# Shorter row-statistics chain on GpSimd, reordered k/v projection with split waits, and last-chunk stores shared between two DMA queues

A Trainium2 kernel in raw Bass, reviewed for correctness before it was run.

## The reference

~~~python
import numpy as np
import jax
import jax.numpy as jnp
def _softmax(x, axis=-1):
    return jax.nn.softmax(x, axis=axis)
def _gelu(x):
    return jax.nn.gelu(x, approximate=True)
def _silu(x):
    return jax.nn.silu(x)
def _sigmoid(x):
    return jax.nn.sigmoid(x)
def _layernorm(x, axis=-1, eps=1e-05):
    m = jnp.mean(x, axis=axis, keepdims=True)
    v = jnp.var(x, axis=axis, keepdims=True)
    return (x - m) / jnp.sqrt(v + eps)
def _scatter_add(tgt, idx, src, axis=0):
    return tgt.at[idx].add(src)
def _segment_sum(src, seg, n):
    return jax.ops.segment_sum(src, seg, n)
kernel_name = 'mk_recurrent_d1_jaxref_r2_b293b9'
def setup_inputs(seed: int=0):
    np.random.seed(seed)
    _w = jnp.asarray
    def _L0_attn_setup():
        import jax, jax.numpy as jnp
        import numpy as np
        HIDDEN = 512
        MEM = 128
        DECAY = 0.99
        def _reference_tuple_inner(x, Wq, Wk, Wv, Wo, gate, M0):
            b = x.shape[0]
            q = jnp.einsum('bsh,mh->bsm', x, Wq)
            k = jnp.einsum('bsh,mh->bsm', x, Wk)
            v = jnp.einsum('bsh,mh->bsm', x, Wv)
            qT = jnp.swapaxes(q, 0, 1)
            kT = jnp.swapaxes(k, 0, 1)
            vT = jnp.swapaxes(v, 0, 1)
            def step(M, qkv):
                q_t, k_t, v_t = qkv
                r_t = q_t @ M.T
                outer = v_t.T @ k_t / b
                M_new = DECAY * M + outer
                return (M_new, r_t)
            _, rT = jax.lax.scan(step, M0, (qT, kT, vT))
            retrieved = jnp.swapaxes(rT, 0, 1)
            output = jnp.einsum('bsm,hm->bsh', retrieved, Wo)
            gate_value = jax.nn.sigmoid(gate)
            return (output * gate_value, gate_value)
        key = jax.random.key(seed)
        ks = jax.random.split(key, 6)
        x = jax.random.normal(ks[0], (4, 2048, HIDDEN), dtype=jnp.float32)
        scale = 0.02
        Wq = jax.random.normal(ks[1], (MEM, HIDDEN), dtype=jnp.float32) * scale
        Wk = jax.random.normal(ks[2], (MEM, HIDDEN), dtype=jnp.float32) * scale
        Wv = jax.random.normal(ks[3], (MEM, HIDDEN), dtype=jnp.float32) * scale
        Wo = jax.random.normal(ks[4], (HIDDEN, MEM), dtype=jnp.float32) * scale
        gate = jnp.zeros((1,), dtype=jnp.float32)
        M0 = jnp.zeros((MEM, MEM), dtype=jnp.float32)
        return {'x': x, 'Wq': Wq, 'Wk': Wk, 'Wv': Wv, 'Wo': Wo, 'gate': gate, 'M0': M0}
    _L0_attn_in = _L0_attn_setup()
    def _L0_ffn_setup():
        import jax, jax.numpy as jnp
        import numpy as np
        B, S, H, F, G = (8, 1024, 512, 2048, 128)
        EPS = 1e-05
        def _dequant(q, scales, g):
            K, N = q.shape
            w = (q.astype(jnp.float32) - 128.0).reshape(K // g, g, N) * scales[:, None, :]
            return w.reshape(K, N)
        key = jax.random.key(seed)
        ks = jax.random.split(key, 8)
        x = jax.random.normal(ks[0], (B, S, H), dtype=jnp.float32)
        ln_gamma = jnp.ones((H,), jnp.float32)
        ln_beta = jnp.zeros((H,), jnp.float32)
        fc1_q = jax.random.randint(ks[1], (H, F), 0, 128, dtype=jnp.int32)
        fc2_q = jax.random.randint(ks[2], (F, H), 0, 128, dtype=jnp.int32)
        fc1_scales = jax.random.uniform(ks[3], (H // G, F), jnp.float32) * 0.02 + 0.001
        fc2_scales = jax.random.uniform(ks[4], (F // G, H), jnp.float32) * 0.02 + 0.001
        fc1_bias = jax.random.normal(ks[5], (F,), jnp.float32) * 0.02
        fc2_bias = jax.random.normal(ks[6], (H,), jnp.float32) * 0.02
        return {'x': x, 'ln_gamma': ln_gamma, 'ln_beta': ln_beta, 'fc1_q': fc1_q, 'fc1_scales': fc1_scales, 'fc1_bias': fc1_bias, 'fc2_q': fc2_q, 'fc2_scales': fc2_scales, 'fc2_bias': fc2_bias}
    _L0_ffn_in = _L0_ffn_setup()
    _d = {'L0_attn_x': _L0_attn_in['x'], 'L0_attn_Wq': _L0_attn_in['Wq'], 'L0_attn_Wk': _L0_attn_in['Wk'], 'L0_attn_Wv': _L0_attn_in['Wv'], 'L0_attn_Wo': _L0_attn_in['Wo'], 'L0_attn_gate': _L0_attn_in['gate'], 'L0_attn_M0': _L0_attn_in['M0'], 'L0_ffn_ln_gamma': _L0_ffn_in['ln_gamma'], 'L0_ffn_ln_beta': _L0_ffn_in['ln_beta'], 'L0_ffn_fc1_q': _L0_ffn_in['fc1_q'], 'L0_ffn_fc1_scales': _L0_ffn_in['fc1_scales'], 'L0_ffn_fc1_bias': _L0_ffn_in['fc1_bias'], 'L0_ffn_fc2_q': _L0_ffn_in['fc2_q'], 'L0_ffn_fc2_scales': _L0_ffn_in['fc2_scales'], 'L0_ffn_fc2_bias': _L0_ffn_in['fc2_bias']}
    _x0 = _d['L0_attn_x']
    _d['L0_attn_x'] = jax.random.normal(jax.random.fold_in(jax.random.key(seed), 1), (4, 2048, 512), dtype=_x0.dtype)
    del _x0
    return _d
def reference(L0_attn_x, L0_attn_Wq, L0_attn_Wk, L0_attn_Wv, L0_attn_Wo, L0_attn_gate, L0_attn_M0, L0_ffn_ln_gamma, L0_ffn_ln_beta, L0_ffn_fc1_q, L0_ffn_fc1_scales, L0_ffn_fc1_bias, L0_ffn_fc2_q, L0_ffn_fc2_scales, L0_ffn_fc2_bias):
    def _L0_attn_ref(x, Wq, Wk, Wv, Wo, gate, M0):
        import jax, jax.numpy as jnp
        import numpy as np
        HIDDEN = 512
        MEM = 128
        DECAY = 0.99
        def _reference_tuple_inner(x, Wq, Wk, Wv, Wo, gate, M0):
            b = x.shape[0]
            q = jnp.einsum('bsh,mh->bsm', x, Wq)
            k = jnp.einsum('bsh,mh->bsm', x, Wk)
            v = jnp.einsum('bsh,mh->bsm', x, Wv)
            qT = jnp.swapaxes(q, 0, 1)
            kT = jnp.swapaxes(k, 0, 1)
            vT = jnp.swapaxes(v, 0, 1)
            def step(M, qkv):
                q_t, k_t, v_t = qkv
                r_t = q_t @ M.T
                outer = v_t.T @ k_t / b
                M_new = DECAY * M + outer
                return (M_new, r_t)
            _, rT = jax.lax.scan(step, M0, (qT, kT, vT))
            retrieved = jnp.swapaxes(rT, 0, 1)
            output = jnp.einsum('bsm,hm->bsh', retrieved, Wo)
            gate_value = jax.nn.sigmoid(gate)
            return (output * gate_value, gate_value)
        return _reference_tuple_inner(x, Wq, Wk, Wv, Wo, gate, M0)[0]
    def _L0_ffn_ref(x, ln_gamma, ln_beta, fc1_q, fc1_scales, fc1_bias, fc2_q, fc2_scales, fc2_bias):
        import jax, jax.numpy as jnp
        import numpy as np
        B, S, H, F, G = (8, 1024, 512, 2048, 128)
        EPS = 1e-05
        def _dequant(q, scales, g):
            K, N = q.shape
            w = (q.astype(jnp.float32) - 128.0).reshape(K // g, g, N) * scales[:, None, :]
            return w.reshape(K, N)
        residual = x
        mu = jnp.mean(x, axis=-1, keepdims=True)
        var = jnp.mean(jnp.square(x - mu), axis=-1, keepdims=True)
        h = (x - mu) * jax.lax.rsqrt(var + EPS) * ln_gamma + ln_beta
        hf = h.reshape(-1, H)
        w1 = _dequant(fc1_q, fc1_scales, G)
        y = hf @ w1 + fc1_bias
        y = jax.nn.silu(y)
        w2 = _dequant(fc2_q, fc2_scales, G)
        z = y @ w2 + fc2_bias
        return residual + 0.5 * z.reshape(residual.shape)
    x = L0_attn_x
    xn = _layernorm(x, axis=-1)
    s = _L0_attn_ref(xn, L0_attn_Wq, L0_attn_Wk, L0_attn_Wv, L0_attn_Wo, L0_attn_gate, L0_attn_M0)
    g = _silu(_L0_ffn_ref(xn, L0_ffn_ln_gamma, L0_ffn_ln_beta, L0_ffn_fc1_q, L0_ffn_fc1_scales, L0_ffn_fc1_bias, L0_ffn_fc2_q, L0_ffn_fc2_scales, L0_ffn_fc2_bias))
    x = x + s * g
    return x
_drawn_inputs = setup_inputs
def setup_inputs(seed=0):
    import zlib
    import numpy as np
    out = dict(_drawn_inputs(seed))
    spreads = {'L0_attn_M0': (0.0, 0.1), 'L0_ffn_ln_gamma': (1.0, 0.2), 'L0_ffn_ln_beta': (0.0, 0.1)}
    factors = {}
    for name, (base, spread) in spreads.items():
        noise = np.random.default_rng([zlib.crc32(name.encode()), seed]).standard_normal(out[name].shape)
        drawn = base * np.exp(spread * noise) if base else spread * noise
        out[name] = jnp.asarray(drawn.astype(out[name].dtype))
    for name, factor in factors.items():
        out[name] = (out[name] * factor).astype(out[name].dtype)
    return out
~~~

## The kernel before

This version passed the check below.

Parts that the change does not touch are left out, as marked.

~~~python
from contextlib import ExitStack
import numpy as np
import concourse.bass as bass
from concourse import mybir
F32 = mybir.dt.float32
F16 = mybir.dt.float16
I32 = mybir.dt.int32
ALU = mybir.AluOpType
ACT = mybir.ActivationFunctionType
AX = mybir.AxisListType
P = 128
EPS = 1e-5
DECAY = float(np.float32(0.99))
ZERO_POINT = 128.0
G_SCALE = 1024.0
TOP = 2.0 ** 14
ROW_STEPS = 12
TINY = 1e-30
EXACT_Q = 1920.0
SCALE_FLOOR = 2.0 ** -60
STEPS = 64
LAG = 3
Y_RING = 6
S_RING = 5
KC, FB, NT = 4, 16, 4
TILE_AT, JOB_AT = (1, 13, 25, 37), (0, 4, 7, 11, 14)
TURN_AT = (52, 54, 57, 60)
Q_AT = 3
Q_LAG, K_LAG, V_LAG, KT_LAG, R_LAG, S_LAG, GHIGH_LAG, HFULL_LAG = 1, 1, 2, 1, 1, 1, 1, 2
GATE_AT = (17, 19, 21, 29)
STATS_AT, MOMENTS_AT = (0, 1, 2, 3), (5, 6)
FIRST_STATS_AT, FIRST_MOMENTS_AT = (18, 20, 22, 24), (26, 27)
MASK_LAG, MEM_LAG, GLOW_LAG, YHIGH_LAG, YLOW_LAG = 1, 1, 3, 1, 2
HSPLIT_LAG = 3
NORMALISE_AT = (36, 38, 40, 42)
PREPARE_AT, ROWS_AT, FIRST_ROWS_AT = (0, 3, 15, 18), 7, 28
LAST_PREPARE_AT = (44, 46, 48, 50)
ADD_AT, OUT_AT = (13, 14, 17, 20), (18, 22, 26, 30)
# ... lines 39 to 42 left out
Z_AT = 4 * LAG + 4 * (FB - 1) - STEPS
LAST_SUM_AT, LAST_GATE_AT = (tuple(Z_AT + i + n for i in range(NT)) for n in (0, 1))
LAST_OUT_AT = (Z_AT + 2, Z_AT + 4, Z_AT + 5, Z_AT + 6)
TAIL_STEPS = 36
SIDE = {Q_AT: ("q", 0)}
for _i in range(NT):
    for _n, _job in enumerate(("kv", "kt", "scores", "read", "wo")):
        SIDE[TILE_AT[_i] + JOB_AT[_n]] = (_job, _i)
    SIDE[TURN_AT[_i]] = ("turn", _i)
def build(nc, x, wqkv, wo, gate, m0, q1, q2, b2, params, out):
    B, S, H = x.shape
    M = m0.shape[0]
    F = q1.shape[1]
    TAU = P // B
    T = NT * P
    STEPS_T = NT * TAU
    NCH = S // STEPS_T
    QKV = 3 * M
    DECAY_TILE = DECAY ** TAU
    assert H == KC * P and F == FB * P and M == P
    NJ = NCH * FB
    SLOTS = NCH * STEPS + TAIL_STEPS
    def side_job(G):
        c, e = divmod(G, STEPS)
        if G < 0 or e not in SIDE:
            return None
        job, i = SIDE[e]
        c += 1 if job == "turn" else 0
        return (job, c, i) if c < NCH and not (job == "turn" and c == 0) else None
    def job_behind(G, lag, kind):
# ... lines 73 to 94 left out
    JOBS = [(G, side_job(G)) for G in range(SLOTS) if side_job(G)]
    JOB_BANK = {G: n % 2 for n, (G, _) in enumerate(JOBS)}
    JOB_BEFORE = {G: JOBS[n - 2][1] if n >= 2 else None for n, (G, _) in enumerate(JOBS)}
# ... lines 98 to 101 left out
    with ctx:
        def sb(name, shape, dt):
            return ctx.enter_context(nc.sbuf_tensor(name, shape, dt))
        def sem(name):
            return ctx.enter_context(nc.semaphore(name))
        ratio2_dram = nc.dram_tensor("ratio2_dram", [FB, H], F32).ap()
# ... lines 108 to 162 left out
        EPS_AT, MINUS_HALF, HALF, G_SCALE_AT, MINUS_ONE = range(5)
        row_const = sb("row_const", [P, 5, NT], F32)
        xt = sb("xt", [P, NT, H], F32)
        x_again = sb("x_again", [P, NT, H], F32)
        g_rows = sb("g_rows", [P, NT, H], F32)
        s_rows = sb("s_rows", [P, S_RING, H], F32)
        g_hi = sb("g_hi", [P, KC, T], F16)
        g_lo = sb("g_lo", [P, KC, T], F16)
        h_full = sb("h_full", [P, 2, T], F32)
        h_split = sb("h_split", [P, 2, 2, KC, T], F16)
# ... lines 173 to 175 left out
        y_hi, y_lo = y_split[:, 0], y_split[:, 1]
        z_rows = sb("z_rows", [P, NT, H], F32)
        xz = sb("xz", [P, 2, H], F32)
        kv = sb("kv", [P, 2, 2 * M], F32)
# ... lines 180 to 185 left out
        q1_in_sb = [v.rearrange("p (k n) -> p k n", k=KC) for v in
                    (y_split[:].rearrange("p s j n -> p (s j n)").bitcast(I32)[:, 0:KC * T],
                     h_split[:, 1].rearrange("p s k n -> p (s k n)").bitcast(I32),
                     z_rows[:].rearrange("p j n -> p (j n)").bitcast(I32),
                     x_again[:].rearrange("p j n -> p (j n)").bitcast(I32))]
        wqkv_in = s_rows[:, S_RING - 3:S_RING].rearrange("p i h -> p (i h)").rearrange("p (k n) -> p k n", k=KC)
        stat6 = sb("stat6", [P, NT, 6], F32)
        mv = sb("mv", [P, 2, NT, 2], F32)
        row_z = sb("row_z", [P, 3, 2, NT], F32)
        rs = row_z[:, :, 0, :]
        nmr = row_z[:, :, 1, :]
        gs = sb("gs", [P, 2, NT], F32)
        g_shift = sb("g_shift", [P, 2, NT], F32)
        v2 = sb("v2", [P, 4, NT], F32)
        row_c = sb("row_c", [P, 2, 3, NT], F32)
        blk = [ctx.enter_context(nc.psum_tensor(f"blk{n}", [P, T], F32)) for n in range(2)]
        blk2 = ctx.enter_context(nc.psum_tensor("blk2", [P, NT, H], F32))
        side = [ctx.enter_context(nc.psum_tensor(f"side{n}", [P, T], F32)) for n in range(2)]
        first_turn_bank = [blk2[:, k, :] for k in range(KC)]
        top_bank = [side[0], side[1], side[0], blk2[:, 0, :]]
        par_in, wq_in, wo_in, m_in, gate_in = (
            sem(n) for n in ("par_in", "wq_in", "wo_in", "m_in", "gate_in"))
        q1_in = [sem(f"q1_in{n}") for n in range(4)]
        q2_in = [sem(f"q2_in{n}") for n in range(4)]
        x_in = sem("x_in")
        x_again_in = [sem(f"x_again_in{n}") for n in range(4)]
        dve_link, pool_link = sem("dve_link"), sem("pool_link")
        gate_done, wo_gated = sem("gate_done"), sem("wo_gated")
        tops_zero, ones_done = sem("tops_zero"), sem("ones_done")
        tops_made, tops_turned, diag_made, tops_spread = (
            sem(n) for n in ("tops_made", "tops_turned", "diag_made", "tops_spread"))
        wqkv_scale, first_g_hi_done = sem("wqkv_scale"), sem("first_g_hi_done")
        q2_scaled = sem("q2_scaled")
        h_scales, s1_scaled, q1_scale, wqkv_split = (
            sem(n) for n in ("h_scales", "s1_scaled", "q1_scale", "wqkv_split"))
        ident_done, tau_made, tau_done, decay_done, in_c_done = (
            sem(n) for n in ("ident_done", "tau_made", "tau_done", "decay_done", "in_c_done"))
        const_done = sem("const_done")
        slow_known, slow_q1_known = sem("slow_known"), sem("slow_q1_known")
        q1_wide, q1_hi_done, q1_redone = sem("q1_wide"), sem("q1_hi_done"), sem("q1_redone")
        wqkv_hi_done = sem("wqkv_hi_done")
        q1_low_zero = sem("q1_low_zero")
        q1_done, q1_ready = sem("q1_done"), sem("q1_ready")
        row_c_done = sem("row_c_done")
# ... lines 230 to 236 left out
        ratio2_made, ratio2_stored = sem("ratio2_made"), sem("ratio2_stored")
        ratio2_in = [sem(f"ratio2_in{n}") for n in range(4)]
        b2_in, b2_halved = sem("b2_in"), sem("b2_halved")
        xz_scaled, xz_done = sem("xz_scaled"), sem("xz_done")
        z_out, z_sum, z_sum_last = sem("z_out"), sem("z_sum"), sem("z_sum_last")
        z_silu = sem("z_silu")
        z_mul, z_mul_odd, out_done, out_done_odd = (
            sem(n) for n in ("z_mul", "z_mul_odd", "out_done", "out_done_odd"))
        q2_wide, q2_hi_done, q2_done = sem("q2_wide"), sem("q2_hi_done"), sem("q2_done")
        out_free = [sem(f"out_free{n}") for n in range(NT)]
        bn_done = sem("bn_done")
        mv_done = sem("mv_done")
        rows_step = sem("rows_step")
        rows_done = sem("rows_done")
        g_done = sem("g_done")
        turn_done = sem("turn_done")
        h_full_done = sem("h_full_done")
        g_lo_done = sem("g_lo_done")
        h_hi_done = sem("h_hi_done")
        h_done = sem("h_done")
        q_done, q_out = sem("q_done"), sem("q_out")
        kv_done = sem("kv_done")
        kv_out = sem("kv_out")
        kt_done = sem("kt_done")
        kt_out = sem("kt_out")
# ... lines 262 to 268 left out
        block = ctx.enter_context(nc.Block())
        def wait(eng, s, count):
            if count > 0:
                eng.wait_ge(s, count)
        def g_wait(eng, c):
            eng.wait_ge(g_done, NT * (c + 1))
        def by_pool(c, i):
            return not (c == NCH - 1 and i % 2 == 1)
        def pool_count(c, i):
            return NT * c + (i // 2 if c == NCH - 1 else i) + 1
        def odd_count(i):
            return i // 2 + 1
        @block.sync
        def _(sp):
            def load_x(c):
                for b in range(B):
                    sp.dma_start(xt[b * TAU:(b + 1) * TAU, :, :],
                                 x[b, c * STEPS_T:(c + 1) * STEPS_T, :].rearrange("(i t) h -> t i h", t=TAU)
                                 ).then_inc(x_in, 16)
            def load_again(c, i):
                at = c * STEPS_T + i * TAU
                for b in range(B):
                    sp.dma_start(x_again[b * TAU:(b + 1) * TAU, i, :], x[b, at:at + TAU, :]
                                 ).then_inc(x_again_in[i], 16)
            def store(c, i):
                if by_pool(c, i):
                    sp.wait_ge(out_done, pool_count(c, i))
                else:
                    sp.wait_ge(out_done_odd, odd_count(i))
                at = c * STEPS_T + i * TAU
                for b in range(B):
                    sp.dma_start(out[b, at:at + TAU, :], z_rows[b * TAU:(b + 1) * TAU, i, :]
                                 ).then_inc(out_free[i], 16)
            load_x(0)
            sp.dma_start(wqkv_in, wqkv).then_inc(wq_in, 16)
            for n in range(4):
                sp.dma_start(q1_in_sb[n], q1.rearrange("(g p) (n c) -> n p g c", p=P, n=4)[n]
                             ).then_inc(q1_in[n], 16)
            sp.dma_start(wo_sb[:], wo).then_inc(wo_in, 16)
            sp.dma_start(mem_t[:], m0).then_inc(m_in, 16)
            sp.dma_start(b2_half[:], b2.partition_broadcast(P)).then_inc(b2_in, 16)
            for n in range(4):
                sp.dma_start(q2_in_sb[:, 4 * n:4 * n + 4, :], q2.rearrange("(n j p) h -> n p j h", n=4, p=P)[n]
                             ).then_inc(q2_in[n], 16)
# ... lines 313 to 321 left out
            sp.wait_ge(q1_ready, 1)
            for c in range(NCH + 1):
                if 0 < c < NCH - 1:
                    g_wait(sp, c)
                    load_x(c + 1)
                for i in range(NT):
                    if c > 0:
                        store(c - 1, i)
                    if c < NCH:
                        load_again(c, i)
            for n in range(NT):
                sp.wait_ge(out_free[n], 64 * NCH)
        @block.tensor
        def _(pe):
            def bank_free(G):
                if JOB_BEFORE[G] is None:
                    return
                job, c, i = JOB_BEFORE[G]
                n = 4 * c + i + 1
                if job == "q":
                    pe.wait_ge(q_out, c + 1)
                elif job == "kv":
                    pe.wait_ge(kv_out, 2 * n)
                elif job == "kt":
                    pe.wait_ge(kt_out, n)
                elif job == "scores":
                    pe.wait_ge(masked, n)
                elif job == "read":
                    pe.wait_ge(mem_done, n)
                elif job == "wo":
                    pe.wait_ge(s_out, n)
                else:
                    pe.wait_ge(g_lo_done, n)
            def turn(c, k, bank):
                if k == 0:
# ... lines 357 to 360 left out
            def run_side(G):
                job, c, i = side_job(G)
                bank = side[JOB_BANK[G]]
                bank_free(G)
                if job == "turn":
                    turn(c, i, bank)
                elif job == "q":
                    for k in range(KC):
                        for n, (a, w) in enumerate(((g_hi, wqkv_hi), (g_lo, wqkv_hi), (g_hi, wqkv_lo))):
                            mm = pe.matmul(bank[:], w[:, k, 0:M], a[:, k, :],
                                           start=(k == 0 and n == 0), stop=(k == KC - 1 and n == 2))
                    mm.then_inc(q_done, 1)
                elif job == "kv":
                    if i == 0:
                        pe.wait_ge(g_lo_done, 4 * c + 4)
                    if c == 0 and i == 0:
                        pe.wait_ge(wqkv_split, 1)
                    rows = slice(i * P, (i + 1) * P)
                    for k in range(KC):
                        for n, (a, w) in enumerate(((g_hi, wqkv_hi), (g_lo, wqkv_hi), (g_hi, wqkv_lo))):
                            mm = pe.matmul(bank[:, 0:2 * M], a[:, k, rows], w[:, k, M:],
                                           start=(k == 0 and n == 0), stop=(k == KC - 1 and n == 2))
                    mm.then_inc(kv_done, 1)
                elif job == "kt":
                    pe.wait_ge(kv_out, 2 * (4 * c + i + 1))
                    pe.transpose(bank[:, 0:P], kv[:, i % 2, 0:M], ident[:]).then_inc(kt_done, 1)
                elif job == "scores":
                    pe.wait_ge(kt_out, 4 * c + i + 1)
                    if i == 0:
                        pe.wait_ge(q_out, c + 1)
                    pe.matmul(bank[:, 0:P], k_t[:], q_t[:, i * P:(i + 1) * P], start=True, stop=True
                              ).then_inc(scores_done, 1)
                elif job == "read":
                    pe.wait_ge(masked, 4 * c + i + 1)
                    if c == 0 and i == 0:
                        pe.wait_ge(m_in, 16)
                    wait(pe, mem_done, 4 * c + i)
                    pe.matmul(bank[:, 0:P], mem_t[:], q_t[:, i * P:(i + 1) * P], start=True, stop=False)
                    pe.matmul(bank[:, 0:P], kv[:, i % 2, M:], s_mask[:], start=False, stop=True)
                    pe.matmul(bank[:, P:2 * P], kv[:, i % 2, 0:M], kv[:, i % 2, M:],
                              start=True, stop=True).then_inc(read_done, 1)
                elif job == "wo":
                    pe.wait_ge(r_out, 4 * c + i + 1)
                    if c == 0 and i == 0:
                        pe.wait_ge(wo_gated, 1)
                    pe.matmul(bank[:], r_t[:], wo_sb[:], start=True, stop=True).then_inc(wo_done, 1)
            def ffn1(J, g, slow):
                c, j = divmod(J, FB)
                if g == 0:
                    wait(pe, silu_done, J - 1)
                else:
                    pe.wait_ge(blk_scaled, FC1_SCALED[J, g - 1])
                if j == 0:
                    pe.wait_ge(h_done, 4 * c + g + 1)
                if c == 0:
                    pe.wait_ge(q1_done, 4 * (j // 4) + g + 1)
                terms = [(0, h_hi), (0, h_lo)] + ([(1, h_hi)] if slow else [])
                for n, (w, a) in enumerate(terms):
                    mm = pe.matmul(blk[J % 2][:], q1_sb[:, g, j // 4, w, j % 4 * P:(j % 4 + 1) * P],
                                   a[:, c % 2, g, :], start=(g == 0 and n == 0),
                                   stop=(g == KC - 1 and n == len(terms) - 1), skip_group_check=True)
                mm.then_inc(blk_done, 1)
            def ffn2(J, i, slow):
                c, j = divmod(J, FB)
                if j == 0:
                    wait(pe, z_out, NT * (c - 1) + i + 1)
                else:
                    pe.wait_ge(blk2_scaled, fc2_scaled_count(J - 1, i))
                if i == 0:
                    pe.wait_ge(y_lo_done, J + 1)
                    if c == 0:
                        pe.wait_ge(q2_done, j + 1)
                rows = slice(i * P, (i + 1) * P)
                terms = [(y_hi, 0), (y_lo, 0)] + ([(y_hi, 1)] if slow else [])
                for n, (y, part) in enumerate(terms):
# ... lines 436 to 490 left out
        def _(act):
            act.dma_start(par[:], params).then_inc(par_in, 16)
            act.dma_start(gate_c[:, 0:1], gate.partition_broadcast(P)).then_inc(gate_in, 16)
            act.wait_ge(gate_in, 16)
            act.activation(gate_c[:, 1:2], gate_c[:, 0:1], ACT.Sigmoid).then_inc(gate_done, 1)
            act.wait_ge(const_done, 1)
            act.activation(q1_sb[:].rearrange("p g q t n -> p (g q) t n")[:, :, 1, :],
                           zero_c[:].unsqueeze(1).to_broadcast([P, FB, T]), ACT.Copy).then_inc(q1_low_zero, 1)
            def g_high(c, k, bank):
                act.wait_ge(turn_done, 4 * c + k + 1)
                wait(act, kv_done, 4 * c)
                wait(act, q_done, c)
                made = act.activation(g_hi[:, k, :], bank[:], ACT.Copy)
                if c == 0:
                    made.then_inc(first_g_hi_done, 1)
            def h_whole(c, k, bank):
                if c == 0:
                    act.wait_ge(h_scales, 1)
                    act.wait_ge(turn_done, k + 1)
                wait(act, h_done, 4 * c + k - 1)
                act.activation(h_full[:, k % 2, :], bank[:], ACT.Identity,
                               bias=beta_s[:, k:k + 1], scale=gamma_s[:, k:k + 1]).then_inc(h_full_done, 1)
            def q_copy(c, i, bank):
                act.wait_ge(q_done, c + 1)
                wait(act, read_done, 4 * c)
                if c == 0:
                    act.wait_ge(in_c_done, 1)
                act.activation(q_t[:], bank[:], ACT.Copy, scale=in_c[:, 0:1]).then_inc(q_out, 1)
            def kv_copy(c, i, n, bank):
                if n == 0:
                    act.wait_ge(kv_done, 4 * c + i + 1)
                    act.wait_ge(row_c_done, c + 1)
                    wait(act, read_done, 4 * c + i - 1)
                act.activation(kv[:, i % 2, n * M:(n + 1) * M], bank[:, n * M:(n + 1) * M], ACT.Copy,
                               scale=row_c[:, c % 2, n, i:i + 1]).then_inc(kv_out, 1)
            def kt_copy(c, i, bank):
                act.wait_ge(kt_done, 4 * c + i + 1)
                wait(act, scores_done, 4 * c + i)
                act.activation(k_t[:], bank[:, 0:P], ACT.Copy).then_inc(kt_out, 1)
            def r_copy(c, i, bank):
                act.wait_ge(read_done, 4 * c + i + 1)
                wait(act, wo_done, 4 * c + i)
                act.activation(r_t[:], bank[:, 0:P], ACT.Copy).then_inc(r_out, 1)
            def s_copy(c, i, bank):
                act.wait_ge(wo_done, 4 * c + i + 1)
                n = 4 * c + i
                if n < S_RING:
                    act.wait_ge(wqkv_split, 1)
                else:
                    act.wait_ge(z_mul, n - S_RING + 1)
                act.activation(s_rows[:, n % S_RING, :], bank[:], ACT.Copy,
                               scale=row_c[:, c % 2, 2, i:i + 1]).then_inc(s_out, 1)
            def rescale(J, g):
                at = g * FB + J % FB
                act.wait_ge(blk_done, FC1_COUNT[J, g])
                act.activation(blk[J % 2][:], blk[J % 2][:], ACT.Copy, scale=ratio1[:, at:at + 1]
                               ).then_inc(blk_scaled, 1)
            def silu(J):
# ... lines 549 to 562 left out
            def gate_silu(c, i):
                if c < NCH - 1:
                    act.wait_ge(z_sum, NT * c + i + 1)
                else:
                    act.wait_ge(z_sum_last, i + 1)
                act.activation(z_rows[:, i, :], z_rows[:, i, :], ACT.Silu).then_inc(z_silu, 1)
            def q1_piece(n, scale, shift):
                g, quarter = n % 4, n // 4
# ... lines 571 to 583 left out
            for k in range(KC):
                h_whole(0, k, first_turn_bank[k])
                g_high(0, k, first_turn_bank[k])
            act.wait_ge(wqkv_scale, 1)
            act.activation(wqkv_hi[:], wqkv_in, ACT.Copy, scale=up_wqkv).then_inc(wqkv_hi_done, 1)
            act.wait_ge(q1_scale, 1)
            slow = act.value_load(slow_q1[0:1, 0:1], min_val=0, max_val=1)
# ... lines 591 to 593 left out
            act.wait_ge(gate_done, 1)
            act.activation(wo_sb[:], wo_sb[:], ACT.Copy, scale=gate_c[:, 1:2]).then_inc(wo_gated, 1)
            act.wait_ge(s1_scaled, 1)
            for G in range(SLOTS):
                if at := fc1_step(G):
                    if at[1] < KC - 1:
                        rescale(*at)
                    else:
                        silu(at[0])
                if G in Q1_AT:
# ... lines 604 to 614 left out
                if at := job_behind(G, KT_LAG, "kt"):
                    kt_copy(*at, side[JOB_BANK[G - KT_LAG]])
                if at := job_behind(G, R_LAG, "read"):
                    r_copy(*at, side[JOB_BANK[G - R_LAG]])
                if at := job_behind(G, S_LAG, "wo"):
                    s_copy(*at, side[JOB_BANK[G - S_LAG]])
                if at := job_behind(G, GHIGH_LAG, "turn"):
                    g_high(*at, side[JOB_BANK[G - GHIGH_LAG]])
                if at := job_behind(G, HFULL_LAG, "turn"):
                    h_whole(*at, side[JOB_BANK[G - HFULL_LAG]])
                if at := finishing(G, GATE_AT, LAST_GATE_AT):
                    gate_silu(*at)
        @block.vector
        def _(dve):
            def stats(c, i):
                if i == 0:
                    dve.wait_ge(x_in, 64 * (c + 1))
                dve.bn_stats(stat6[:, i, :], xt[:, i, :]).then_inc(bn_done, 1)
            def moments(c, i):
                dve.bn_aggr(mv[:, c % 2, i, :], stat6[:, i, :]).then_inc(mv_done, 1)
            def g_low(c, k, bank):
                dve.wait_ge(h_full_done, 4 * c + k + 1)
                if c == 0:
                    dve.wait_ge(first_g_hi_done, k + 1)
                dve.tensor_tensor(g_lo[:, k, :], bank[:], g_hi[:, k, :], ALU.subtract).then_inc(g_lo_done, 1)
            def mask_scores(c, i, bank):
                dve.wait_ge(scores_done, 4 * c + i + 1)
                wait(dve, wo_done, 4 * c + i)
                dve.tensor_tensor(s_mask[:], bank[:, 0:P], mask[:], ALU.mult).then_inc(masked, 1)
            def remember(c, i, bank):
                dve.wait_ge(r_out, 4 * c + i + 1)
                wait(dve, mem_done, 4 * c + i)
                dve.scalar_tensor_tensor(mem_t[:], mem_t[:], DECAY_TILE, bank[:, P:2 * P], ALU.mult, ALU.add
                                         ).then_inc(mem_done, 1)
            def y_high(J):
                dve.wait_ge(silu_done, J + 1)
# ... lines 651 to 657 left out
            def block2_out(J, i):
                c, j = divmod(J, FB)
                dve.wait_ge(blk2_done, NT * J + i + 1)
                if c == 0 and i == 0 and j % 4 == 0:
                    dve.wait_ge(ratio2_in[j // 4], 16)
                if j < FB - 1:
                    dve.tensor_tensor(blk2[:, i, :], blk2[:, i, :], ratio2_rows[:, j, :], ALU.mult
                                      ).then_inc(blk2_scaled, 1)
                else:
                    wait(dve, out_free[i], 64 * c)
                    dve.scalar_tensor_tensor(z_rows[:, i, :], blk2[:, i, :], unit2[:, 0:1], ratio2_rows[:, j, :],
                                             ALU.mult, ALU.mult).then_inc(z_out, 1)
            def tail_sum(c, i):
                dve.wait_ge(z_out, NT * c + i + 1)
                dve.wait_ge(xz_done, NT * c + i + 1)
                dve.tensor_tensor(z_rows[:, i, :], z_rows[:, i, :], last_xz[:, i, :], ALU.add).then_inc(z_sum_last, 1)
            def tail_output(c, i):
                dve.wait_ge(z_silu, NT * c + i + 1)
                dve.wait_ge(s_out, NT * c + i + 1)
                dve.tensor_tensor(z_rows[:, i, :], z_rows[:, i, :], s_rows[:, (NT * c + i) % S_RING, :], ALU.mult
                                  ).then_inc(z_mul_odd, 1)
                dve.wait_ge(z_mul_odd, odd_count(i))
                dve.tensor_tensor(z_rows[:, i, :], z_rows[:, i, :], x_again[:, i, :], ALU.add
                                  ).then_inc(out_done_odd, 1)
            links = [0]
            def link(ins):
# ... lines 684 to 773 left out
            link(dve.reciprocal(up_wqkv, pow2[:, 1:2]))
            dve.tensor_scalar(up_wqkv, up_wqkv, TOP, None, ALU.mult).then_inc(wqkv_scale, 1)
            top_of_q1(1)
            dve.wait_ge(decay_done, 1)
# ... lines 778 to 794 left out
            g_low(0, 3, first_turn_bank[3])
            dve.wait_ge(wqkv_hi_done, 1)
            dve.scalar_tensor_tensor(wqkv_lo[:].rearrange("p k n -> p (k n)"),
                                     wqkv_in.rearrange("p k n -> p (k n)"), up_wqkv,
                                     wqkv_hi[:].rearrange("p k n -> p (k n)"), ALU.mult, ALU.subtract
                                     ).then_inc(wqkv_split, 1)
            def q1_parts():
                dve.wait_ge(q1_low_zero, 1)
# ... lines 803 to 819 left out
            for G in range(SLOTS):
# ... lines 821 to 828 left out
                if at := job_behind(G, MEM_LAG, "read"):
                    remember(*at, side[JOB_BANK[G - MEM_LAG]])
                if (at := fc1_step(G - YHIGH_LAG) if G >= YHIGH_LAG else None) and at[1] == KC - 1:
                    y_high(at[0])
                if (at := fc1_step(G - YLOW_LAG) if G >= YLOW_LAG else None) and at[1] == KC - 1:
                    y_low(at[0])
                if (at := finishing(G, ADD_AT, LAST_SUM_AT)) and at[0] == NCH - 1:
                    tail_sum(*at)
                if (at := finishing(G, OUT_AT, LAST_OUT_AT)) and not by_pool(*at):
                    tail_output(*at)
                if G == RATIO2_AT:
# ... lines 840 to 850 left out
                if G - Q2_HIGH_LAG in Q2_AT:
                    q2_high(Q2_AT.index(G - Q2_HIGH_LAG))
                stats_at, moments_at = (STATS_AT, MOMENTS_AT) if c else (FIRST_STATS_AT, FIRST_MOMENTS_AT)
                if ahead and e in stats_at:
                    stats(c + 1, stats_at.index(e))
                if ahead and e == moments_at[0]:
                    dve.wait_ge(bn_done, 4 * (c + 1) + NT)
                if ahead and e in moments_at:
                    for i in (0, 1):
                        moments(c + 1, 2 * moments_at.index(e) + i)
        @block.gpsimd
        def _(pool):
            links = [0]
            def link(ins):
                links[0] += 1
                ins.then_inc(pool_link, 1)
                pool.wait_ge(pool_link, links[0])
            def normalise(c, i):
                if i == 0 and c > 0:
                    pool.wait_ge(turn_done, 4 * c)
                pool.tensor_scalar(g_rows[:, i, :], xt[:, i, :], gs[:, c % 2, i:i + 1], g_shift[:, c % 2, i:i + 1],
                                   ALU.mult, ALU.add).then_inc(g_done, 1)
            def rows(c):
                pool.wait_ge(mv_done, 4 * c + 4)
                parity = c % 2
                mean, var = mv[:, parity, :, 0], mv[:, parity, :, 1]
                t = [v2[:, n, :] for n in range(4)]
                count = [ROW_STEPS * c]
                def step(ins):
                    count[0] = count[0] + 1
                    ins.then_inc(rows_step, 1)
                    pool.wait_ge(rows_step, count[0])
                step(pool.tensor_tensor(t[0], var, row_const[:, EPS_AT, :], ALU.add))
                step(pool.tensor_tensor(rs[:, c % 3, :], t[0], row_const[:, MINUS_HALF, :], ALU.pow))
                step(pool.tensor_tensor(t[1], var, rs[:, c % 3, :], ALU.mult))
                step(pool.tensor_tensor(t[2], t[1], rs[:, c % 3, :], ALU.mult))
                step(pool.tensor_tensor(t[3], t[2], row_const[:, EPS_AT, :], ALU.add))
                step(pool.tensor_tensor(t[0], t[3], row_const[:, MINUS_HALF, :], ALU.pow))
                step(pool.tensor_tensor(t[1], t[3], row_const[:, HALF, :], ALU.pow))
                step(pool.tensor_tensor(t[2], t[0], rs[:, c % 3, :], ALU.mult))
                step(pool.tensor_tensor(gs[:, parity, :], t[2], row_const[:, G_SCALE_AT, :], ALU.mult))
                step(pool.tensor_tensor(t[3], mean, gs[:, parity, :], ALU.mult))
                step(pool.tensor_tensor(g_shift[:, parity, :], t[3], row_const[:, MINUS_ONE, :], ALU.mult))
                if c == 0:
                    for i in range(NT):
                        normalise(0, i)
                step(pool.tensor_tensor(t[3], mean, rs[:, c % 3, :], ALU.mult))
                pool.tensor_tensor(nmr[:, c % 3, :], t[3], row_const[:, MINUS_ONE, :], ALU.mult
                                   ).then_inc(rows_done, 1)
            def row_scales(c):
                if c == 0:
                    pool.wait_ge(in_c_done, 1)
                for n, by in enumerate((in_c[:, 0:1], in_c[:, 1:2], powers[:, 0:1])):
                    last = pool.tensor_tensor(row_c[:, c % 2, n, :], v2[:, 1, :], by.to_broadcast([P, NT]), ALU.mult)
                last.then_inc(row_c_done, 1)
            def h_high(c, k):
                pool.wait_ge(h_full_done, 4 * c + k + 1)
                if k == 0 and c == 1:
                    pool.wait_ge(q1_done, FB // 2)
                    pool.wait_ge(q1_ready, 1)
                if k == 0 and c >= 2:
                    pool.wait_ge(blk_done, FC1_COUNT[FB * (c - 1) - 1, KC - 1])
                pool.tensor_copy(h_hi[:, c % 2, k, :], h_full[:, k % 2, :]).then_inc(h_hi_done, 1)
# ... lines 914 to 921 left out
            def prepare(c, i):
                n = NT * c + i
                if c == 0 and i == 0:
                    pool.wait_ge(b2_halved, 1)
                if i == 0:
                    pool.wait_ge(rows_done, c + 1)
                pool.wait_ge(x_again_in[i], 64 * (c + 1))
                to = xz[:, i % 2, :]
                if c == NCH - 1:
                    to = last_xz[:, i, :]
                    if i == 0:
                        pool.wait_ge(turn_done, KC * NCH)
                elif i >= 2:
                    pool.wait_ge(z_sum, NT * c + i - 1)
                elif c > 0:
                    pool.wait_ge(z_sum, NT * (c - 1) + i + 3)
                pool.tensor_scalar(to, x_again[:, i, :], rs[:, c % 3, i:i + 1], nmr[:, c % 3, i:i + 1],
                                   ALU.mult, ALU.add).then_inc(xz_scaled, 1)
                pool.wait_ge(xz_scaled, n + 1)
                pool.tensor_tensor(to, to, b2_half[:], ALU.add).then_inc(xz_done, 1)
            def add_z(c, i):
                pool.wait_ge(xz_done, NT * c + i + 1)
                pool.wait_ge(z_out, NT * c + i + 1)
                pool.tensor_tensor(z_rows[:, i, :], z_rows[:, i, :], xz[:, i % 2, :], ALU.add).then_inc(z_sum, 1)
            def output(c, i):
                n = NT * c + i
                pool.wait_ge(z_silu, n + 1)
                pool.wait_ge(s_out, n + 1)
                pool.tensor_tensor(z_rows[:, i, :], z_rows[:, i, :], s_rows[:, n % S_RING, :], ALU.mult
                                   ).then_inc(z_mul, 1)
                pool.wait_ge(z_mul, pool_count(c, i))
# ... lines 953 to 956 left out
            pool.iota(tau_i[:, 0:1], [[1, 1]], base=0, channel_multiplier=1).then_inc(tau_made, 1)
            pool.iota(tau_row[:], [[0, B], [1, TAU]], base=0, channel_multiplier=0).then_inc(tau_made, 1)
            pool.memset(tops[:], 0.0).then_inc(tops_zero, 1)
            link(pool.memset(ident[:], 0.0))
# ... lines 961 to 963 left out
            for at, value in ((EPS_AT, EPS), (MINUS_HALF, -0.5), (HALF, 0.5), (G_SCALE_AT, G_SCALE),
                              (MINUS_ONE, -1.0)):
                pool.memset(row_const[:, at, :], value).then_inc(const_done, 1)
            pool.memset(decay_c[:], DECAY).then_inc(const_done, 1)
            pool.wait_ge(const_done, 8)
            pool.wait_ge(tau_done, 1)
            pool.tensor_tensor(powers[:, 0:2], decay_c[:], tau_c[:], ALU.pow).then_inc(decay_done, 1)
            rows(0)
            row_scales(0)
# ... lines 973 to 997 left out
_INS = ["x", "wqkv", "wo", "gate", "m0", "q1", "q2", "b2", "params"]
def kernel(L0_attn_x, L0_attn_Wq, L0_attn_Wk, L0_attn_Wv, L0_attn_Wo, L0_attn_gate, L0_attn_M0,
# ... lines 1000 to 1017 left out
    for name in _INS:
        a = np.ascontiguousarray(values[name])
        arrays[f"in_{name}"] = a
        args.append(nc.dram_tensor(f"in_{name}", a.shape, mybir.dt.from_np(a.dtype), kind="ExternalInput").ap())
    out = nc.dram_tensor("out", L0_attn_x.shape, F32, kind="ExternalOutput").ap()
# ... lines 1023 to 1025 left out
~~~

## The change

The change trims latency in three places. The GpSimd row statistics drop two dependent steps: the mean is negated once into a fifth scratch row, and the square root becomes a product with the reciprocal root already computed. The k/v projection runs all its `g_hi` terms first, so it can start before `g_lo` and `wqkv_lo` are ready. In the last chunk the ScalarE queue stores row tile 1 and half of row tile 3, so SP no longer issues every final store.

~~~diff
--- before.py
+++ after.py
@@ -13,9 +13,9 @@
 DECAY = float(np.float32(0.99))
 ZERO_POINT = 128.0
 G_SCALE = 1024.0
 TOP = 2.0 ** 14
-ROW_STEPS = 12
+ROW_STEPS = 10
 TINY = 1e-30
 EXACT_Q = 1920.0
 SCALE_FLOOR = 2.0 ** -60
 STEPS = 64
@@ -195,9 +195,9 @@
         rs = row_z[:, :, 0, :]
         nmr = row_z[:, :, 1, :]
         gs = sb("gs", [P, 2, NT], F32)
         g_shift = sb("g_shift", [P, 2, NT], F32)
-        v2 = sb("v2", [P, 4, NT], F32)
+        v2 = sb("v2", [P, 5, NT], F32)
         row_c = sb("row_c", [P, 2, 3, NT], F32)
         blk = [ctx.enter_context(nc.psum_tensor(f"blk{n}", [P, T], F32)) for n in range(2)]
         blk2 = ctx.enter_context(nc.psum_tensor("blk2", [P, NT, H], F32))
         side = [ctx.enter_context(nc.psum_tensor(f"side{n}", [P, T], F32)) for n in range(2)]
@@ -213,9 +213,9 @@
         gate_done, wo_gated = sem("gate_done"), sem("wo_gated")
         tops_zero, ones_done = sem("tops_zero"), sem("ones_done")
         tops_made, tops_turned, diag_made, tops_spread = (
             sem(n) for n in ("tops_made", "tops_turned", "diag_made", "tops_spread"))
-        wqkv_scale, first_g_hi_done = sem("wqkv_scale"), sem("first_g_hi_done")
+        wqkv_scale, g_hi_done = sem("wqkv_scale"), sem("g_hi_done")
         q2_scaled = sem("q2_scaled")
         h_scales, s1_scaled, q1_scale, wqkv_split = (
             sem(n) for n in ("h_scales", "s1_scaled", "q1_scale", "wqkv_split"))
         ident_done, tau_made, tau_done, decay_done, in_c_done = (
@@ -245,9 +245,9 @@
         q2_wide, q2_hi_done, q2_done = sem("q2_wide"), sem("q2_hi_done"), sem("q2_done")
         out_free = [sem(f"out_free{n}") for n in range(NT)]
         bn_done = sem("bn_done")
         mv_done = sem("mv_done")
-        rows_step = sem("rows_step")
+        rows_step, mean_turned = sem("rows_step"), sem("mean_turned")
         rows_done = sem("rows_done")
         g_done = sem("g_done")
         turn_done = sem("turn_done")
         h_full_done = sem("h_full_done")
@@ -277,8 +277,10 @@
         def pool_count(c, i):
             return NT * c + (i // 2 if c == NCH - 1 else i) + 1
         def odd_count(i):
             return i // 2 + 1
+        def by_scalar(c, i, b):
+            return c == NCH - 1 and (i == 1 or i == 3 and b >= B // 2)
         @block.sync
         def _(sp):
             def load_x(c):
                 for b in range(B):
@@ -292,12 +294,14 @@
                                  ).then_inc(x_again_in[i], 16)
             def store(c, i):
                 if by_pool(c, i):
                     sp.wait_ge(out_done, pool_count(c, i))
-                else:
+                elif not by_scalar(c, i, 0):
                     sp.wait_ge(out_done_odd, odd_count(i))
                 at = c * STEPS_T + i * TAU
                 for b in range(B):
+                    if by_scalar(c, i, b):
+                        continue
                     sp.dma_start(out[b, at:at + TAU, :], z_rows[b * TAU:(b + 1) * TAU, i, :]
                                  ).then_inc(out_free[i], 16)
             load_x(0)
             sp.dma_start(wqkv_in, wqkv).then_inc(wq_in, 16)
@@ -370,15 +374,19 @@
                             mm = pe.matmul(bank[:], w[:, k, 0:M], a[:, k, :],
                                            start=(k == 0 and n == 0), stop=(k == KC - 1 and n == 2))
                     mm.then_inc(q_done, 1)
                 elif job == "kv":
+                    rows = slice(i * P, (i + 1) * P)
                     if i == 0:
-                        pe.wait_ge(g_lo_done, 4 * c + 4)
+                        pe.wait_ge(g_hi_done, 4 * c + 4)
                     if c == 0 and i == 0:
-                        pe.wait_ge(wqkv_split, 1)
-                    rows = slice(i * P, (i + 1) * P)
-                    for k in range(KC):
-                        for n, (a, w) in enumerate(((g_hi, wqkv_hi), (g_lo, wqkv_hi), (g_hi, wqkv_lo))):
+                        pe.wait_ge(wqkv_hi_done, 1)
+                    for n, (a, w) in enumerate(((g_hi, wqkv_hi), (g_hi, wqkv_lo), (g_lo, wqkv_hi))):
+                        if c == 0 and i == 0 and n == 1:
+                            pe.wait_ge(wqkv_split, 1)
+                        if i == 0 and n == 2:
+                            pe.wait_ge(g_lo_done, 4 * c + 4)
+                        for k in range(KC):
                             mm = pe.matmul(bank[:, 0:2 * M], a[:, k, rows], w[:, k, M:],
                                            start=(k == 0 and n == 0), stop=(k == KC - 1 and n == 2))
                     mm.then_inc(kv_done, 1)
                 elif job == "kt":
@@ -499,11 +507,9 @@
             def g_high(c, k, bank):
                 act.wait_ge(turn_done, 4 * c + k + 1)
                 wait(act, kv_done, 4 * c)
                 wait(act, q_done, c)
-                made = act.activation(g_hi[:, k, :], bank[:], ACT.Copy)
-                if c == 0:
-                    made.then_inc(first_g_hi_done, 1)
+                act.activation(g_hi[:, k, :], bank[:], ACT.Copy).then_inc(g_hi_done, 1)
             def h_whole(c, k, bank):
                 if c == 0:
                     act.wait_ge(h_scales, 1)
                     act.wait_ge(turn_done, k + 1)
@@ -623,8 +629,15 @@
                 if at := job_behind(G, HFULL_LAG, "turn"):
                     h_whole(*at, side[JOB_BANK[G - HFULL_LAG]])
                 if at := finishing(G, GATE_AT, LAST_GATE_AT):
                     gate_silu(*at)
+            for i in (1, 3):
+                act.wait_ge(out_done_odd, odd_count(i))
+                at = (NCH - 1) * STEPS_T + i * TAU
+                for b in range(B):
+                    if by_scalar(NCH - 1, i, b):
+                        act.dma_start(out[b, at:at + TAU, :], z_rows[b * TAU:(b + 1) * TAU, i, :]
+                                      ).then_inc(out_free[i], 16)
         @block.vector
         def _(dve):
             def stats(c, i):
                 if i == 0:
@@ -634,9 +647,9 @@
                 dve.bn_aggr(mv[:, c % 2, i, :], stat6[:, i, :]).then_inc(mv_done, 1)
             def g_low(c, k, bank):
                 dve.wait_ge(h_full_done, 4 * c + k + 1)
                 if c == 0:
-                    dve.wait_ge(first_g_hi_done, k + 1)
+                    dve.wait_ge(g_hi_done, k + 1)
                 dve.tensor_tensor(g_lo[:, k, :], bank[:], g_hi[:, k, :], ALU.subtract).then_inc(g_lo_done, 1)
             def mask_scores(c, i, bank):
                 dve.wait_ge(scores_done, 4 * c + i + 1)
                 wait(dve, wo_done, 4 * c + i)
@@ -873,31 +886,30 @@
             def rows(c):
                 pool.wait_ge(mv_done, 4 * c + 4)
                 parity = c % 2
                 mean, var = mv[:, parity, :, 0], mv[:, parity, :, 1]
-                t = [v2[:, n, :] for n in range(4)]
+                t = [v2[:, n, :] for n in range(5)]
                 count = [ROW_STEPS * c]
                 def step(ins):
                     count[0] = count[0] + 1
                     ins.then_inc(rows_step, 1)
                     pool.wait_ge(rows_step, count[0])
                 step(pool.tensor_tensor(t[0], var, row_const[:, EPS_AT, :], ALU.add))
                 step(pool.tensor_tensor(rs[:, c % 3, :], t[0], row_const[:, MINUS_HALF, :], ALU.pow))
+                pool.tensor_tensor(t[4], mean, row_const[:, MINUS_ONE, :], ALU.mult).then_inc(mean_turned, 1)
                 step(pool.tensor_tensor(t[1], var, rs[:, c % 3, :], ALU.mult))
                 step(pool.tensor_tensor(t[2], t[1], rs[:, c % 3, :], ALU.mult))
                 step(pool.tensor_tensor(t[3], t[2], row_const[:, EPS_AT, :], ALU.add))
                 step(pool.tensor_tensor(t[0], t[3], row_const[:, MINUS_HALF, :], ALU.pow))
-                step(pool.tensor_tensor(t[1], t[3], row_const[:, HALF, :], ALU.pow))
                 step(pool.tensor_tensor(t[2], t[0], rs[:, c % 3, :], ALU.mult))
                 step(pool.tensor_tensor(gs[:, parity, :], t[2], row_const[:, G_SCALE_AT, :], ALU.mult))
-                step(pool.tensor_tensor(t[3], mean, gs[:, parity, :], ALU.mult))
-                step(pool.tensor_tensor(g_shift[:, parity, :], t[3], row_const[:, MINUS_ONE, :], ALU.mult))
+                pool.wait_ge(mean_turned, c + 1)
+                step(pool.tensor_tensor(g_shift[:, parity, :], t[4], gs[:, parity, :], ALU.mult))
                 if c == 0:
                     for i in range(NT):
                         normalise(0, i)
-                step(pool.tensor_tensor(t[3], mean, rs[:, c % 3, :], ALU.mult))
-                pool.tensor_tensor(nmr[:, c % 3, :], t[3], row_const[:, MINUS_ONE, :], ALU.mult
-                                   ).then_inc(rows_done, 1)
+                step(pool.tensor_tensor(t[1], t[3], t[0], ALU.mult))
+                pool.tensor_tensor(nmr[:, c % 3, :], t[4], rs[:, c % 3, :], ALU.mult).then_inc(rows_done, 1)
             def row_scales(c):
                 if c == 0:
                     pool.wait_ge(in_c_done, 1)
                 for n, by in enumerate((in_c[:, 0:1], in_c[:, 1:2], powers[:, 0:1])):
~~~

## The check

The check is the build for the chip, then a run in the instruction-level simulator with its race detector on. The run must end, and the outputs must be finite and agree with the reference within bounds. The ways it can end:

A. it passes
B. a data race: two accesses to the same memory (SBUF, PSUM or DRAM) that nothing orders, a PSUM bank conflict among them
C. a semaphore race: a wait that different increments can meet, or an increment or clear that is not ordered with a wait and can change what the wait sees
D. deadlock or hang: instructions wait on each other for ever, whether the build finds the cycle, the simulator stops, or the run times out
E. NaN or inf turns up in an output or on the way
F. wrong values: finite, but they differ from the reference by more than the check allows
G. a read of memory that was never written or still holds another tile's data, or an access out of bounds
H. the build refuses the kernel: no space, an operand or instruction that the hardware rules do not allow, or a check of the builder such as low-precision accumulation
I. the chip stops the program with an error

## The review, before the run

**Row statistics.** The new `rows` calls `step` ten times: two before `t[4]`, five from `t[1]` to `t[2] = t[0]*rs`, then `gs`, `g_shift`, and `t[1] = t[3]*t[0]`. `ROW_STEPS = 10` matches, so `count = [ROW_STEPS * c]` agrees with `rows_step` in every chunk.

`t[4]` is written outside the step chain. Its first reader, `g_shift`, follows `pool.wait_ge(mean_turned, c + 1)`, and `mean_turned` rises once per `rows`.

`t[3]` is no longer overwritten by `mean * gs`, so it still holds var·rs²+eps at the last step. `t[0]` holds its −0.5 power, and the product is the square root that `row_scales` reads from `v2[:, 1, :]`. The step's own wait orders that read. Moving the sign from the product to the mean is exact, and the new root differs by rounding only.

Reuse across chunks: `nmr` reads `t[4]` without an immediate wait, and the next `rows` writes `t[4]` after two waited steps. `row_scales` reading `v2[:, 1, :]` against step 3 of the next `rows` already had this shape in the passing version. `rs` has three slots, and `prepare` waits `rows_done` before the slot comes round. The last read of `mv` is now earlier than before.

**`g_hi_done`.** ACT increments it four times in the preamble and four times per later chunk. The kv job waits `4 * c + 4`, and the chunk-0 `g_low` waits `k + 1`. All increments come from one in-order engine.

**kv job.** With n outside and k inside, `start` falls on the first matmul issued and `stop` on the last.
- n=0 reads `g_hi` and `wqkv_hi`, guarded by `g_hi_done` and `wqkv_hi_done`.
- n=1 reads `wqkv_lo`, guarded by `wqkv_split`.
- n=2 reads `g_lo`, guarded by `g_lo_done` at `4 * c + 4`.

Later tiles and `q` at slot 3 follow in PE order. `g_high` still waits `kv_done` at `4 * c` before overwriting `g_hi`. `g_low` follows through `h_full_done`.

Bank for c>0: two jobs before kv(c,0) is turn(c,2), so `bank_free` waits `g_lo_done >= 4c+3`. `g_low(c,3)` may still be reading, but in the other side bank.

**Least trusted place: kv(0,0).** It has no `JOB_BEFORE` and writes `side[0]`, which also appears twice in `top_bank`. The old wait on `wqkv_split` put this write behind the whole DVE preamble, but `wqkv_hi_done` alone does not cover the later q1 maximum.

PE order closes most of this. Slot 0 should run `ffn1(0,0)`, which waits `q1_done >= 1`. Before slot 0 PE also waits for `slow_q1_known`, and DVE signals `slow_q1_known` after it has read the spread maximum. A problem needs a DVE read of `side[0]` after `slow_q1_known`, in lines not shown. The chunk-0 turns use `blk2`, not the side banks.

**Stores.** In the last chunk `by_scalar` takes tile 1 (b=0..3) and tile 3 (b=2,3). SP skips those and still waits `out_done_odd >= 2` for tile 3, b=0,1. ACT waits 1, then 2, before its DMAs.
- `out_free[1]` gets 4×16 from ACT, and `out_free[3]` gets 2×16 from each queue. SP's closing wait of `64 * NCH` = 1024 therefore needs every store.
- The last DVE wait on `out_free[i]` is 64·15. It precedes these DMAs through `out_done_odd`, so the two queues cannot satisfy it early.
- Each DRAM row is written once, and no later instruction writes `z_rows`.

**Deadlock.** ACT's new waits come after its whole slot loop, and DVE's tail needs only ACT work inside that loop. The kv waits depend on nothing later in PE's program.

**Space.** `v2` grows by 16 bytes per partition and there is one more semaphore. Neither looks likely to reach a limit, though the full allocation is not visible.

Chances: A 88%, B 5%, C 2%, D 1%, E 0.5%, F 1%, G 0.5%, H 2%, I 0%.

Forecast: A

## The result

The version passed the check. It also gave the right result on a Trainium2 chip.

## An earlier try

An earlier version of this change failed with a data race:

~~~text
RaceCondition: Single-core race (core 0)
READ(wqkv_hi) without proper synchronization with prior op WRITE(wqkv_hi) which is Activation instruction #21, but this READ is only synchronized with Activation instructions through #20.
Prior Instruction I-31561 : ACT Activation wait:S[wqkv_scale]>=1 out=[dt.float16@wqkv_hi_set:[[1536, 128], [1, 1536]]] in=[dt.float32@s_rows_set+1024:[[2560, 128], [1, 1536]], 0, dt.float32@up_set+1:[[6, 128], [1, 1]], 0] func=ActivationFunctionType.Copy  update:S[wqkv_hi_done]++1
Current Instruction I-779 :  PE Matmult wait:S[g_hi_done]>=4 out=[dt.float32@side0_set:[[512, 128], [1, 256]]] in=[dt.float16@wqkv_hi_set+128:[[1536, 128], [1, 256]], dt.float16@g_hi_set:[[2048, 128], [1, 128]]] start_tensor_calc=True stop_tensor_calc=False tile_size=(128, 128) tile_position=(0, 0) 
~~~

From that version to this one:

~~~diff
--- before.py
+++ after.py
@@ -372,18 +372,20 @@
                     for k in range(KC):
                         for n, (a, w) in enumerate(((g_hi, wqkv_hi), (g_lo, wqkv_hi), (g_hi, wqkv_lo))):
                             mm = pe.matmul(bank[:], w[:, k, 0:M], a[:, k, :],
                                            start=(k == 0 and n == 0), stop=(k == KC - 1 and n == 2))
                     mm.then_inc(q_done, 1)
                 elif job == "kv":
                     rows = slice(i * P, (i + 1) * P)
                     if i == 0:
                         pe.wait_ge(g_hi_done, 4 * c + 4)
+                    if c == 0 and i == 0:
+                        pe.wait_ge(wqkv_hi_done, 1)
                     for n, (a, w) in enumerate(((g_hi, wqkv_hi), (g_hi, wqkv_lo), (g_lo, wqkv_hi))):
                         if c == 0 and i == 0 and n == 1:
                             pe.wait_ge(wqkv_split, 1)
                         if i == 0 and n == 2:
                             pe.wait_ge(g_lo_done, 4 * c + 4)
                         for k in range(KC):
                             mm = pe.matmul(bank[:, 0:2 * M], a[:, k, rows], w[:, k, M:],
                                            start=(k == 0 and n == 0), stop=(k == KC - 1 and n == 2))
                     mm.then_inc(kv_done, 1)
~~~

## Which parts matter

Each of these was run through the same check:

- the change without its part at lines 885 to 899 (from `step(pool.tensor_tensor(t[1], var, rs[:, c % 3, :], ALU.mult))`) of the kernel before: failed with a data race ("RaceCondition: Single-core race (core 0) / READ(v2) without proper synchronization with prior op WRITE(v2) which is Pool instruction #56, but this READ is only synchronized with Pool instructions through #53. / Prior Instruction I-39862 :  PL TensorTensor wait:S[mv_done]>=8 out=[dt.float32@v2_set:[[20, 128], [1, 4]]] in=[dt.float32@mv_set+9:[[16, 128], [2, 4]], dt.float32@row_const_set:[[20, 128], [1, 4]]] op=AluOpType.add  update:S[rows_step]++1")

## Why

**First read of `wqkv_hi` (decided by a run).** In the passing version, kv(0,0) waited for `wqkv_split` before its first matmul. DVE signals `wqkv_split` only after `dve.wait_ge(wqkv_hi_done, 1)`, so that one wait covered both halves of the weights.

The change delays `wqkv_split` to `n == 1`, and the `n == 0` terms then lose that cover. In ACT order the last preamble `g_high` comes before `act.activation(wqkv_hi[:], wqkv_in, ...)`, with only a wait on `wqkv_scale` between. So `g_hi_done >= 4` says nothing about `wqkv_hi`.

The earlier try had only that wait. The detector reported a read of `wqkv_hi` ordered through ACT instruction #20 while the write is #21. The added `pe.wait_ge(wqkv_hi_done, 1)` is the only difference from that try to this version, and this version passes.

`q` needs no wait of its own on these weights. It sits at slot 3, after kv(0,0) at slot 1, in PE order.

**The other kv operands.** `wqkv_lo` waits for `wqkv_split` at `n == 1`. `g_lo` waits for `g_lo_done` at `4 * c + 4` at `n == 2`. The new loop order still issues `start` first (k=0, n=0) and `stop` last (k=3, n=2), so there is one accumulation group and `kv_done` rides on its last matmul. `g_high` waits for `kv_done` at `4 * c` before it overwrites `g_hi`, so early reuse is still blocked.

**Step count (decided by a run).** The new `rows` calls `step` ten times and `ROW_STEPS = 10`. The old body called it twelve times.

The run without the part at lines 885 to 899 puts the twelve steps back while the constant stays 10. After `rows(0)` the semaphore stands at 12, but `rows(1)` starts counting at 10. Its first wait is for 11, which is already met.

The reported write waits on `mv_done>=8`, which is `4 * c + 4` for c=1, and it is the `var + EPS` add into `t[0]`. The race is on `v2`, at the first step of the second chunk. The reverse mismatch, a constant above the number of steps, was not run; by the code `rows(1)` would wait for a value that its own increments cannot reach.

**`t[4]`.** It is written outside the step chain, and `g_shift` reads it after `pool.wait_ge(mean_turned, c + 1)`. `mean_turned` rises once per `rows`. Whether the later step waits would have ordered it without that semaphore was not run.

**Square root.** `row_scales` still reads `v2[:, 1, :]`, now `t[3] * t[0]`. `t[3]` is no longer reused before that step. The check shows the rounding difference is acceptable.

**Stores.** With B = 4 and 16 chunks, every `out_free[i]` reaches 64 · 16 = 1024. In the last chunk tile 1 takes four DMAs from ACT, and tile 3 takes two from each queue. ACT waits for `out_done_odd`, which follows DVE's last wait on `out_free[i]` (64 · 15 = 960). The new increments therefore cannot meet that wait early.

**Not settled.** The use of `side[0]` by the preamble before kv(0,0) lies partly in lines left out. The pass says it is ordered, but not by which line. No run shows that the change saves time.

## On a chip

The result states that this version also gave the right values on a Trainium2 chip, so correctness is not left to the simulator alone. That result does not cover every timing of the SP and ACT store queues. Nor does it show a gain from splitting the stores: the Trainium skill's "DMA: Bandwidth & Descriptors" page says DMAs from both queues share the same 16 engines, so only issue time can be saved.

## The review in hindsight

The forecast was right. The runs bear on two of its steps. The review counted ten `step` calls against `ROW_STEPS = 10`, and it matched each kv term with its own guard: "n=0 reads `g_hi` and `wqkv_hi`, guarded by `g_hi_done` and `wqkv_hi_done`." The runs show, for one slip at each place, that it gives a data race.

It named kv(0,0) as the least trusted place, which is the job where the earlier try failed. Its reason was the reuse of `side[0]`, though, not the first read of `wqkv_hi`, and the passing run shows no race on that bank.

Its statement that the old `wqkv_split` wait put the write "behind the whole DVE preamble" goes further than the printed code shows. The printed code has `q1_parts` defined after `wqkv_split` and before the slot loop, and where it is called lies in lines left out. The forecast did not depend on it.

## What to carry to other kernels

When a wait moves later so that work can start early, list every operand the early instructions read and find a wait for each, because the old wait may have covered a second buffer through another engine. A wait on a producer engine's increment does not cover what that engine does after the incrementing instruction: here the very next ACT instruction was still open. When a semaphore's base is a constant times the trip number, recount the increments after every edit; with a constant too small, the second trip's first waits are already met by the first trip's increments.
